# A change to a kernel

A Trainium2 kernel in raw Bass. Each change is traced through the code before it is run; then its result is given, and at the end why.

## The inputs

The reference program's inputs, by name, type and shape:

~~~text
x: float32 [4096, 128]
adj: float32 [4096, 4096]
L0_gnn_W: float32 [128, 128]
L0_gnn_b: float32 [128]
L1_gnn_gat_W: float32 [3, 128, 128]
L1_gnn_gat_a: float32 [3, 256, 1]
L1_gnn_edge_Wih: float32 [384, 128]
L1_gnn_edge_Whh: float32 [384, 128]
L1_gnn_edge_bih: float32 [384]
L1_gnn_edge_bhh: float32 [384]
L1_gnn_node_Wih: float32 [384, 128]
L1_gnn_node_Whh: float32 [384, 128]
L1_gnn_node_bih: float32 [384]
L1_gnn_node_bhh: float32 [384]
L2_gnn_W: float32 [128, 128]
L2_gnn_bias: float32 [128]
L2_gnn_b: float32 [1]
L3_gnn_evals: float32 [4096]
L3_gnn_t: float32 [1]
~~~

## The kernel

This version passes the check below. Parts that the changes do not touch are left out, as marked.

~~~python
from contextlib import ExitStack, contextmanager
import concourse.bass as bass
from concourse import mybir
ALU = mybir.AluOpType
ACT = mybir.ActivationFunctionType
F32 = mybir.dt.float32
BF16 = mybir.dt.bfloat16
I32 = mybir.dt.int32
AX_X = mybir.AxisListType.X
P = 128
N = 4096
D = 128
# ... lines 13 to 39 left out
def build(nc, t_in, out, stop=99, force_signed=True):
    with ExitStack() as ctx:
# ... lines 42 to 260 left out
        def gru(src, x, base, dst, wih, whh, bias, scale, own, steps, first_act=None, after_dve=None, sync=None):
# ... lines 262 to 352 left out
        with ExitStack() as c1:
# ... lines 354 to 512 left out
                                        link(nc.vector.tensor_tensor(rem[:, h * NT:(h + 1) * NT],
                                                                     rem[:, h * NT:(h + 1) * NT],
                                                                     p3[:, :, KROWS * h + k], ALU.subtract))
                            nc.vector.tensor_copy(cnt[:, :], cnt[:, :]).then_inc(s_e, 1)
                            dve.wait_ge(s_anyc, 1)
                            nc.vector.tensor_scalar(flag[0:1, :], ps[0:1, 7, 0:1], 1.0, None, ALU.min).then_inc(s_z, 1)
                        @block.tensor
                        def _(pe):
                            pe.wait_ge(s_any, 1)
                            pe.wait_ge(s_e, 1)
                            nc.tensor.matmul(ps[0:1, 7, 0:1], cnt[:, :], onec[:, :], start=True, stop=True)\
                                .then_inc(s_anyc, 1)
                            nc.tensor.transpose(ps[0:HEADS * NT, 6, 0:P], esc[:, 0:HEADS * NT], ident[:, :])
                            nc.tensor.transpose(ps[0:HEADS * NT, 6, P:2 * P], esc[:, HEADS * NT:], ident[:, :])\
                                .then_inc(s_row, 1)
                            for q in range(NT // 4):
                                if q >= 2:
                                    pe.wait_ge(s_pe_, q - 1)
                                for k in range(4):
                                    t = 4 * q + k
                                    last = nc.tensor.transpose(
                                        ps[:, q % 2, :].bitcast(BF16)[:, k * P:(k + 1) * P], pcol[:, t * P:(t + 1) * P],
                                        identb[:, :])
                                last.then_inc(s_pt, 1)
                        @block.scalar
                        def _(act):
                            act.wait_ge(s_row, 1)
                            eT2 = sb("eT2", [P, 2 * P], c=cl)
                            nc.scalar.copy(eT2[0:HEADS * NT, :], ps[0:HEADS * NT, 6, 0:2 * P]).then_inc(s_ec, 1)
                            act.wait_ge(s_ec, 1)
                            for s in range(2):
                                act.dma_start(e_dram[s * HEADS:(s + 1) * HEADS, :].rearrange("h (t p) -> (h t) p", p=P),
                                              eT2[0:HEADS * NT, s * P:(s + 1) * P]).then_inc(s_wr, 16)
                            for q in range(NT // 4):
                                act.wait_ge(s_pt, q + 1)
                                nc.scalar.copy(prow[:, q * 512:(q + 1) * 512],
                                               ps[:, q % 2, :].bitcast(BF16)[:, 0:512]).then_inc(s_pe_, 1)
                            act.wait_ge(s_wr, 32)
                with ExitStack() as cg:
                    own = gru_buffers(cg, "edge")
                    wih, whh = sb("edge_wih", [P, 384], c=cg), sb("edge_whh", [P, 384], c=cg)
                    braw, bias = sb("edge_braw", [P, 768], c=cg), sb("edge_bias", [P, 512], c=cg)
                    s_in, s_b, s_fin, s_dn = sem("edge_in"), sem("edge_bias_ready"), sem("edge_done"), sem("edge_out")
                    pe_f, act_f, dve_f = gru(ns, x, x, ns, wih, whh, bias, diag, own, "edge")
                    with nc.Block() as block:
                        @block.sync
                        def _(sp):
                            sp.dma_start(wih[:, :], t_in["edge_WihT"]).then_inc(s_in, 16)
                            sp.dma_start(whh[:, :], t_in["edge_WhhT"]).then_inc(s_in, 16)
                            sp.dma_start(braw[:, :], t_in["edge_b"].broadcast_to([P, 768])).then_inc(s_in, 16)
                            sp.wait_ge(s_fin, 1)
                            sp.dma_start(edge_dram, ns[:, :]).then_inc(s_dn, 16)
                            sp.wait_ge(s_dn, 16)
                        @block.tensor
                        def _(pe):
                            pe.wait_ge(s_in, 48)
                            pe_f(pe)
                        @block.scalar
                        def _(act):
                            act_f(act)
                        @block.vector
                        def _(dve):
                            dve.wait_ge(s_in, 48)
                            gru_bias(dve, Chain(dve, s_b), braw, bias)
                            dve_f(dve)
                            nc.vector.tensor_copy(col[:, 0:1], diag[:, 0:1]).then_inc(s_fin, 1)
            if stop == 2:
                with ExitStack() as cd:
                    x = sb("dbg", [P, N], c=cd)
                    with nc.Block() as block:
                        @block.sync
                        def _(sp):
                            d = sem("dbg_in")
                            sp.dma_start(x[:, :], edge_dram).then_inc(d, 16)
                            sp.wait_ge(d, 16)
                            store_x(sp, x)
                return
            @contextmanager
            def only_if_signed(eng, signed):
                found = eng.alloc_register(f"negative_weights_{int(signed)}")
# ... lines 593 to 599 stand in the diff
                row = sb("row", [P, N], c=cl)
                score = sb("score", [P, SLOTS * CH], c=cl)
                maskT = [sb(f"maskT{i}", [P, N], BF16, c=cl) for i in range(2)]
                expd = [sb(f"expd{i}", [P, CH], c=cl) for i in range(EXPD)]
                wgt = [sb(f"wgt{i}", [P, CH], c=cl) for i in range(WGT)]
                nbig = sb("minus_big_identity", [P, P], BF16, c=cl)
                mcol = sb("mcol", [P, HEADS * P], BF16, c=cl)
                mrow = [sb(f"mrow{i}", [P, HEADS * P], BF16, c=cl) for i in range(2)]
                nmax = [sb(f"nmax{i}", [P, HEADS], c=cl) for i in range(2)]
                nrem = sb("nrem", [P, HEADS], c=cl)
                mx = sb("mx", [P, HEADS * NCH], c=cl)
                den = sb("den", [P, HEADS * NT * NCH], c=cl)
                iden = sb("iden", [P, HEADS], c=cl)
                es = [sb(f"es{i}", [P, D], c=cl) for i in range(2)]
                s_ebc, s_row, s_mask, s_top, s_top1, s_nm, s_den = [sem(f"gat_{k}") for k in (
                    "ebc_in", "row_in", "mask_steps", "max", "head_max", "negmax", "den")]
                s_blk = [sem(f"gat_blk_in{i}") for i in range(2)]
                s_part, s_mcol, s_mtr, s_mrow, s_lt, s_x, s_r, s_b, s_num = [sem(f"gat_{k}") for k in (
                    "part_steps", "mcol", "mcol_T", "mrow", "mask", "exponent", "expd", "weighted", "summed")]
                s_e, s_es = sem("gat_es_steps"), sem("gat_es")
                s_eout = [sem(f"gat_es_out{i}") for i in range(2)]
                s_dz = sem("gat_diag_cleared")
                s_id2, s_init = sem("gat_init"), sem("gat_mcol_init")
                Q = HEADS * NCH
                def blocks(eng, body, start=0):
                    for t in range(start, 2):
                        body(t, t, 2)
                    with eng.Fori(1, NT // 2 - 1) as r:
                        body(r * 2, 0, 2)
                        body(r * 2 + 1, 1, 2)
                    body(NT - 2, 0, 1)
                    body(NT - 1, 1, 0)
                with nc.Block() as block:
                    @block.sync
                    def _(sp):
                        with only_if_signed(sp, False):
                            for h in range(HEADS):
                                sp.dma_start(ebc[:, h * N:(h + 1) * N],
                                             e_dram[h:h + 1, :].broadcast_to([P, N])).then_inc(s_ebc, 16)
                            def rows(t):
                                for c in range(NCH):
                                    wait_from(sp, s_top, t * Q - NCH + c + 1)
                                    sp.dma_start(row[:, c * CH:(c + 1) * CH],
                                                 adj[bass.ts(t, P), c * CH:(c + 1) * CH]).then_inc(s_row, 16)
                            def store(t, u):
                                sp.wait_ge(s_es, t + 1)
                                sp.dma_start(sup_dram[:, bass.ts(t, P)], es[u][:, :]).then_inc(s_eout[u], 16)
                            rows(0)
                            for u in range(2):
                                sp.dma_start(blk[u][:, :], adjT[u]).then_inc(s_blk[u], 16)
                            rows(1)
                            rows(2)
                            def load(t, u, left):
                                if left:
                                    rows(t + 1)
                                sp.wait_ge(s_b, (t - 1) * Q)
                                sp.dma_start(blk[u][:, :], adjT[t]).then_inc(s_blk[u], 16)
                                store(t - 2, u)
                            blocks(sp, load, start=2)
                            for u in range(2):
                                store(NT - 2 + u, u)
                            for u in range(2):
                                sp.wait_ge(s_eout[u], 16 * NT // 2)
                    @block.vector
                    def _(dve):
                        with only_if_signed(dve, False):
                            def row_mask(t):
                                dve.wait_ge(s_row, (t + 1) * 16 * NCH)
                                nc.vector.tensor_scalar(row[:, :], row[:, :], 0.0, -BIG, ALU.is_equal,
                                                        ALU.mult).then_inc(s_mask, 1)
                                dve.wait_ge(s_mask, t * 2 + 1)
                                d = row[:, bass.ts(t, P)]
                                nc.vector.tensor_tensor(d, d, negdiag[:, :], ALU.add).then_inc(s_mask, 1)
                            def row_piece(t, u, k):
                                h, c = k // NCH, k % NCH
                                slot = k % SLOTS
                                nc.vector.tensor_tensor_reduce(score[:, slot * CH:(slot + 1) * CH],
                                                               row[:, c * CH:(c + 1) * CH],
                                                               ebc[:, h * N + c * CH:h * N + (c + 1) * CH], 1.0, -3.0e38,
                                                               ALU.add, ALU.max, mx[:, k:k + 1]).then_inc(s_top, 1)
# ... lines 680 to 687 left out
                            def slot_free(t, k):
                                wait_from(dve, s_den, t * Q + k + 1 - SLOTS)
# ... lines 690 to 712 left out
                            def weigh(t, u, q):
# ... lines 714 to 717 left out
                                wait_from(dve, s_num, t * Q + q + 1 - WGT)
                                nc.vector.tensor_tensor(wgt[q % WGT][:, :], expd[q % EXPD][:, :], blk[u][:, c * CH:(c + 1) * CH],
# ... lines 720 to 789 left out
                    def _(pe):
                        with only_if_signed(pe, False):
# ... lines 792 to 808 left out
                            def weighted_sum(t, u, q):
# ... lines 810 to 813 left out
                                for k in range(TPC):
                                    j = c * TPC + k
                                    last = nc.tensor.matmul(ps[:, 4 + u, h * D:(h + 1) * D],
                                                            wgt[q % WGT][:, k * P:(k + 1) * P],
# ... lines 818 to 842 left out
                    def _(act):
                        with only_if_signed(act, False):
                            def row_sum(t, u, k):
                                slot = k % SLOTS
# ... lines 847 to 858 left out
                            def body(t, u, left):
                                for q in range(Q):
                                    act.wait_ge(s_x, t * Q + q + 1)
                                    wait_from(act, s_b, t * Q + q + 1 - EXPD)
                                    nc.scalar.activation(expd[q % EXPD][:, :], ps[:, 2 * (q % 2):2 * (q % 2) + 2, :]
# ... lines 864 to 1325 left out
~~~

## The check

Each version is built for the chip and then run in the instruction-level simulator with its race detector on. The run must end, and the outputs must be finite and agree with the reference within bounds. A version can fail by a data race, a semaphore race, a deadlock, NaN or inf, wrong values, a read of memory that it has not written, or a refusal by the build. The simulator fills memory that was never written with NaN and refuses most reads of bytes that still belong to an earlier tile.

## Change 1, to the kernel above

~~~diff
--- before.py
+++ after.py
@@ -593,7 +593,7 @@
                 eng.load(found, flag[0:1, 0:1])
                 with eng.If_eq(found, int(signed)):
                     yield
-            SLOTS, EXPD, WGT = 6, 3, 2
+            SLOTS, EXPD, WGT = 4, 3, 4
             with ExitStack() as cl:
                 ebc = sb("ebc", [P, HEADS * N], c=cl)
                 blk = [sb(f"at{i}", [P, N], c=cl) for i in range(2)]
~~~

### Trace

1. The single hunk changes two of the three ring depths. `SLOTS` goes from 6 to 4: the width of `score`, `slot = k % SLOTS`, the `s_den` wait in `slot_free`. `EXPD` stays 3. `WGT` goes from 2 to 4: the number of `wgt` tiles, the index `q % WGT`, the `s_num` wait in `weigh`. No PSUM bank index uses these names in the printed lines.

2. Constants. `prow[:, q * 512:(q + 1) * 512]` over `NT // 4` trips and `N = 4096` give NT = 32. `CH`, `NCH`, `HEADS` and `TPC` are defined in left-out lines. `ps[:, 4 + u, h * D:(h + 1) * D]` stays in one 512-column bank, so HEADS is at most 4. `expd` of shape `[P, CH]` is filled from `ps[:, 2 * (q % 2):2 * (q % 2) + 2, :]`, two banks, which fits CH = 1024 and NCH = 4. Then Q = 4·HEADS, one of 4, 8, 12, 16.

3. Does SBUF grow? `score` is `[P, SLOTS * CH]`, each `wgt` is `[P, CH]`, both with the default dtype of `sb`. Before: 6 + 2 = 8 units of CH; after: 4 + 4 = 8. With fp32 and CH = 1024, `score` drops from 24576 to 16384 bytes per partition and `wgt` rises from 8192 to 16384. The sum is 32768 bytes both times, so the total is unchanged.

4. Ring index of `wgt`. The slot is `q % WGT`, restarting each block, while the wait counts globally: `wait_from(dve, s_num, t * Q + q + 1 - WGT)`. Is the previous user of the slot always exactly WGT steps back? That needs Q divisible by WGT. With Q a multiple of 4 it is. Taking Q = 8: t=0, q=0..3 give waits −3..0 on fresh slots 0..3. q=4 writes slot 0 and waits 1, the sum of q=0. t=1, q=0 writes slot 0 and waits 5, the sum of global step 4, which read slot 0. t=31, q=7 writes slot 3 and waits 252, step 251, 251 % 4 = 3. The overwrite is covered on every trip.

5. The non-positive waits now reach into q=2 and q=3 of block 0. `wait_from` is left out. Its printed callers already pass negative values, such as `t * Q - NCH + c + 1` = −3 at t=0, c=0. Inside `Fori`, t is at least 2, so the values are 2Q + 1 − 4 or more and positive.

6. New tiles `wgt2`, `wgt3`. The DVE `tensor_tensor(wgt[q % WGT][:, :], ...)` writes the whole tile, and the PE reads `wgt[q % WGT][:, k * P:(k + 1) * P]` with the same index. The PE's wait before that read stands in left-out lines 810 to 813. A deeper `wgt` ring only lowers the `s_num` threshold, which cannot create a cycle.

7. Does the lower `s_num` threshold uncover another buffer? `expd` is guarded by `wait_from(act, s_b, t * Q + q + 1 - EXPD)` and `blk[u]` by `sp.wait_ge(s_b, (t - 1) * Q)`, neither depending on WGT. The `s_num` wait guards the DVE write, whose printed output is `wgt` alone.

8. Ring index of `score`. `slot = k % SLOTS` restarts each block and `slot_free` waits `t * Q + k + 1 - SLOTS`. A count arises against the old constant: 6 divides neither 8 nor 16. With Q = 8 and 6 slots, t=1, k=0 writes slot 0, last used at k=6, and needs 7, while the formula gives 3; an extra wait at the block boundary must have covered it, or Q = 12. With 4 slots the formula is exact: t=0, k=4 waits 1 (k=0, slot 0); t=1, k=0 waits 5 (k=4, slot 0); t=31, k=7 waits 252 (slot 3). `row_sum` uses the same `k % SLOTS`.

9. Can the tighter `s_den` wait deadlock? The DVE now blocks at piece k until `row_sum` of k − 4 is done. `nmax` is `[P, HEADS]` and `mx` is `[P, HEADS * NCH]`, with `s_top1` named "head_max", which points to a maximum per head over NCH = 4 pieces. All four pieces of one head must then be live together, and 4 slots hold exactly those. Piece 4 needs `row_sum(0)`, which needs head 0's maximum to be issued on the DVE before `slot_free(t, 4)`. That order, and the interleaving of `row_sum` with the `expd` activations on ScalarE, lie in left-out lines 680 to 687, 720 to 789 and 847 onward.

10. Weighing. Space is unchanged, and both rings index correctly for Q a multiple of 4. The riskiest new access is the earlier rewrite of a `score` slot, closed by `wait_from(dve, s_den, t * Q + k + 1 - SLOTS)`. The printed lines show no wait cycle; a hang from zero slack in the `score` ring stays the main residual risk. The forecast is a pass.

Verdict before the run: it passes the check (chance of passing: 62 in 100).

### Result

The version passed the check.

## Why change 1 passed

A near version was refused by the build:

~~~text
AssertionError: ran out of SBUF while allocating tensor wgt2 (dt.float32[128, 1024]); need 4096B, have 1920B (base=227424, top=229344)
  line 1322, in kernel: build(nc, args, out, stop=STOP)
  line 604, in build: wgt = [sb(f"wgt{i}", [P, CH], c=cl) for i in range(WGT)]
  line 43, in sb: return c.enter_context(nc.sbuf_tensor(name, shape, dt))
~~~

From that version to this one:

~~~diff
--- before.py
+++ after.py
@@ -594,5 +594,5 @@
                 with eng.If_eq(found, int(signed)):
                     yield
-            SLOTS, EXPD, WGT = 6, 4, 3
+            SLOTS, EXPD, WGT = 4, 3, 4
             with ExitStack() as cl:
                 ebc = sb("ebc", [P, HEADS * N], c=cl)
~~~

The change moves SBUF between two rings inside one `ExitStack`, so space was the nearest limit. The rule comes from the message: all tensors of the scope must fit below `top=229344`. The message gives `dt.float32[128, 1024]`, 4096 bytes per partition for each `wgt` tile. `score`, `expd` and `wgt` use the same default dtype and are multiples of CH, so they take SLOTS + EXPD + WGT units of 4096 bytes.

The passing kernel has 6 + 3 + 2 = 11 units, and `SLOTS, EXPD, WGT = 4, 3, 4` also has 11. The near version's `6, 4, 3` has 13. There `wgt2` is the thirteenth unit: twelve fit, 1920 bytes remained, 4096 were needed, and `nbig`, `mcol` and `mrow` were still to come. With 11 units, 1920 + 4096 = 6016 bytes remain after the last `wgt` tile for those later tensors, as in the passing kernel. The two slots taken from `score` pay for the two added `wgt` tiles.

Slot reuse rests on `wait_from(dve, s_den, t * Q + k + 1 - SLOTS)` and `wait_from(dve, s_num, t * Q + q + 1 - WGT)`, which follow the constants. The simulator reported no race or hang; no run on a chip is shown.

The trace in hindsight. Step 3 decided it: 32768 bytes before and after, and the message confirms fp32 and CH = 1024. Step 2 inferred CH and NCH from a PSUM slice and left HEADS open, so steps 4 and 8 ran on an assumed Q = 8. Step 8 guessed "an extra wait at the block boundary" or Q = 12; the three heads of `L1_gnn_gat_W` and NCH = 4 give Q = 12. Steps 5, 6 and 9 rested on left-out lines: `wait_from`, the PE's wait before reading `wgt`, and the issue order around `slot_free`. The result settles, for the simulator, step 9's doubt about a hang with four `score` slots. The trace did not see that the margin after the rings was only 6016 bytes.

To carry over. When a change retunes several ring depths in one allocation scope, add up the bytes per partition of all the rings before and after. Then check that each slot index and its reuse wait use the same constant.
